# A change to a kernel

A Trainium2 kernel in raw Bass. Each change is traced through the code before it is run; then its result is given, and at the end why.

## The inputs

From the reference program:

~~~python
kernel_name = 'mk_gnn_resnorm_d4_gnn_r8_d2a9d0'
~~~

The reference program's inputs, by name, type and shape:

~~~text
x: float32 [512, 512]
src: int32 [16384]
dst: int32 [16384]
edge_weight: float32 [16384]
L0_gnn_Wqkv: float32 [1536, 512]
L0_gnn_bqkv: float32 [1536]
L0_gnn_Wo: float32 [512, 512]
L0_gnn_bo: float32 [512]
L0_gnn_W1: float32 [512, 512]
L0_gnn_b1: float32 [512]
L0_gnn_g1: float32 [512]
L0_gnn_beta1: float32 [512]
L0_gnn_g2: float32 [512]
L0_gnn_beta2: float32 [512]
L1_gnn_wc: float32 [512, 512]
L1_gnn_wn: float32 [512, 512]
L1_gnn_bias: float32 [512]
L2_gnn_Wq: float32 [512, 512]
L2_gnn_bq: float32 [512]
L2_gnn_Wk: float32 [512, 512]
L2_gnn_bk: float32 [512]
L2_gnn_Wv: float32 [512, 512]
L2_gnn_bv: float32 [512]
L2_gnn_Wo: float32 [512, 512]
L2_gnn_bo: float32 [512]
L2_gnn_W1: float32 [512, 1024]
L2_gnn_b1: float32 [1024]
L2_gnn_W2: float32 [1024, 512]
L2_gnn_b2: float32 [512]
L2_gnn_g1: float32 [512]
L2_gnn_be1: float32 [512]
L2_gnn_g2: float32 [512]
L2_gnn_be2: float32 [512]
L3_gnn_W: float32 [512, 1024]
L3_gnn_b: float32 [512]
~~~

## The kernel

This version passes the check below. Parts that the changes do not touch are left out, as marked.

~~~python
import concourse.bass as bass
from concourse import mybir
from contextlib import ExitStack
FP32 = mybir.dt.float32
BF16 = mybir.dt.bfloat16
FP16 = mybir.dt.float16
I32 = mybir.dt.int32
ALU = mybir.AluOpType
ACT = mybir.ActivationFunctionType
AX = mybir.AxisListType
P = 128
N = 512
D = 512
NB = N // P
H = 8
HD = D // H
E_ = 16384
NT = E_ // P
NG = NT // 2
WIN = 32
NWIN = N // WIN
GI = 4
NI = NG // GI
NEG = -1000000000.0
# ... lines 25 to 30 stand in the diff
        order.append(((stage,) + tuple(index), engine))
    for b in range(NB):
        add("QT", (b,), "A")
# ... lines 34 to 50 stand in the diff
    for b in range(NB):
        add("WO", (b,), "D")
# ... lines 53 to 67 left out
    for b in range(NB):
        add("KT2", (b,), "A")
    for b in range(NB):
# ... lines 71 to 79 stand in the diff
        add("WO2", (b,), "D")
    for b in range(NB):
# ... lines 82 to 98 left out
EMPTIED = {}
for _k, (_name, _engine) in enumerate(ORDER):
    EMPTIED[_name] = (_engine, 1 + sum(e == _engine for _, e in ORDER[:_k]))
VECTORS_0 = ["bv0", "bo0", "b10", "g10", "be10", "g20", "be20"]
VECTORS_2 = ["bv2", "bo2", "b22", "g12", "be12", "g22", "be22"]
def gnn_program(nc, a, out):
    ctx = ExitStack()
    with ctx:
        def sb(name, shape, dt=FP32):
            return ctx.enter_context(nc.sbuf_tensor(name, shape, dt))
        def sem(name):
            return ctx.enter_context(nc.semaphore(name))
        key_dram = nc.dram_tensor("key_scratch", [NT, P], FP32, kind="Internal").ap()
        X = sb("X", [P, NB, D])
        XT = sb("XT", [P, NB, N])
        HH = sb("HH", [P, NB, D])
        RB = sb("RB", [P, NB, D])
        QB = sb("QB", [P, NB, N])
        KB = sb("KB", [P, NB, N])
        VB = sb("VB", [P, NB, D])
        WA = sb("WA", [P, 3, NB, D])
        WB = sb("WB", [P, NB, D])
        WC = sb("WC", [P, NB, D])
# ... lines 122 to 136 stand in the diff
        ident = sb("ident", [P, P])
        ones_row = sb("ones_row", [1, P])
# ... lines 139 to 143 left out
        nmax = sb("nmax", [P, H * NB])
# ... lines 145 to 153 left out
        row = sb("row", [1, 4 * P])
        hf = HH[:, :, :].rearrange("p b n -> p (b n)")
# ... lines 156 to 175 stand in the diff
        ring = bank[4:8]
        group_bank = [bank[i][:, 0:NB * 2 * WIN].rearrange("p (b k n) -> p b k n", b=NB, k=2) for i in range(2)]
        loads = {}
        def load_sem(name):
            loads[name] = sem("ld_" + name)
            return loads[name]
        ring_full = sem("ring_full")
        act_emptied = sem("act_emptied")
        dve_emptied = sem("dve_emptied")
# ... lines 185 to 193 left out
        zeroed = sem("zeroed")
        diag_set = sem("diag_set")
        compared = sem("compared")
        flags_done = sem("flags_done")
# ... lines 198 to 203 left out
        group_folded = sem("group_folded")
        group_added = sem("group_added")
        bias_built = sem("bias_built")
        count_built = sem("count_built")
# ... lines 208 to 213 stand in the diff
        out_taken = sem("out_taken")
        stats_ready = sem("stats_ready")
# ... lines 216 to 220 left out
        centered = sem("centered")
        soft_exp = sem("soft_exp")
        soft_sum = sem("soft_sum")
# ... lines 224 to 230 stand in the diff
            eng.wait_ge(act_emptied if engine == "A" else dve_emptied, count)
        def wait_full(eng, name):
            eng.wait_ge(ring_full, POS[name] + 1)
        def bank_of(name):
            return ring[POS[name] % R]
        def blocks(w):
            return w.rearrange("(k p) n -> p k n", p=P)
# ... lines 238 to 242 left out
        slot = {v: i for i, v in enumerate(VECTORS_0)} | {v: i for i, v in enumerate(VECTORS_2)} | \
            {"bias1": 7, "b3": 8}
        @block.sync
        def _(sp):
            def load(name, dst, src):
                sp.dma_start(dst, src).then_inc(loads[name], 16)
# ... lines 249 to 256 left out
            sp.wait_ge(key_ready, 1)
            sp.dma_start(key_dram, nat[:, 3, :]).then_inc(key_stored, 16)
            load("wk0", WA[:, 1, :, :], blocks(a["wqkv0"][:, D:2 * D]))
            sp.wait_ge(key_stored, 16)
            flat = key_dram.rearrange("t e -> (t e)")
            for c in range(4):
                load(f"key{c}", G[:, c * 4096:(c + 1) * 4096], flat[c * 4096:(c + 1) * 4096].partition_broadcast(P))
# ... lines 264 to 294 stand in the diff
            sp.wait_ge(out_stored, 16 * NB)
        @block.gpsimd
        def _(pool):
            steps = [0]
            def link(ins):
                steps[0] += 1
                ins.then_inc(pool_step, 1)
                pool.wait_ge(pool_step, steps[0])
# ... lines 303 to 305 left out
            pool.memset(ones_row[:, :], 1.0).then_inc(consts, 1)
# ... lines 307 to 314 left out
            pool.memset(A_SD[:, :, :], 0.0).then_inc(zeroed, 1)
            link(pool.memset(W_SD[:, :, :], NEG))
# ... lines 317 to 331 stand in the diff
                with pool.Fori(0, NI) as i:
                    for q in range(GI):
# ... lines 334 to 341 left out
            pool.engine_nop().then_inc(count_built, 1)
            def resid(out_, x_, vector):
                pool.tensor_tensor(out_, x_, vec[:, slot[vector], :], ALU.add).then_inc(resid_ready, 1)
            pool.wait_ge(bias_built, 1)
            pool.wait_ge(loads["x"], 16)
            pool.wait_ge(loads["bo0"], 16)
            pool.wait_ge(loads["be20"], 16)
# ... lines 349 to 356 stand in the diff
                pool.wait_ge(h_ready, b + 1)
                resid(RB[:, b, :], HH[:, b, :], "b10")
            pool.wait_ge(loads["bias1"], 16)
            for b in range(NB):
                pool.wait_ge(x_ready, b + 1)
                resid(RB[:, b, :], X[:, b, :], "bias1")
            pool.wait_ge(loads["bo2"], 16)
# ... lines 364 to 378 stand in the diff
                resid(VB[:, b, :], X[:, b, :], "be22")
            pool.wait_ge(loads["b22"], 16)
# ... lines 381 to 387 left out
        def _(act):
            act.wait_ge(loads["col"], 16)
            act.activation(q0s[:, 0, :], col[:, 0, :], ACT.Copy, scale=SCALE).then_inc(act_step, 1)
            act.activation(q0s[:, 1, :], col[:, 2, :], ACT.Copy, scale=SCALE).then_inc(act_step, 1)
            act.wait_ge(act_step, 2)
            def evac(name, dst, bias=None, scale=1.0, func=ACT.Identity, src=None):
                wait_full(act, name)
                src = bank_of(name)[:, :] if src is None else src(bank_of(name))
                if bias is None:
                    ins = act.activation(dst, src, ACT.Copy, scale=scale)
                else:
                    ins = act.activation(dst, src, func, bias=bias, scale=scale)
                ins.then_inc(act_emptied, 1)
            def turned(name, dst, b):
                evac(name, dst[:, :, b * P:(b + 1) * P], src=lambda t: t[:, :].rearrange("p (k n) -> p k n", k=NB))
            n_std = [0]
            def std():
                act.wait_ge(stats_ready, n_std[0] + 1)
                k = n_std[0] % 2
                act.activation(sd[:, k, :], mv[:, k, 1:2], ACT.Sqrt, bias=eps[:, :]).then_inc(std_ready, 1)
                n_std[0] += 1
            for b in range(NB):
# ... lines 410 to 415 stand in the diff
                act.activation(cnt_g[:, q % 2, :, :], group_bank[q % 2][:, :, 0, :], ACT.Copy).then_inc(count_ready, 1)
            act.wait_ge(base_ready, 1)
# ... lines 418 to 422 left out
            with act.Else():
                with act.Fori(0, NWIN) as w:
                    with act.Fori(0, NI) as i:
                        for q in range(GI):
                            take_counts(w * NG + i * GI + q, q)
            for b in range(NB):
# ... lines 429 to 436 stand in the diff
            for h in range(H):
                for b in range(NB):
                    if h + 1 < H:
                        exp0(h + 1, b)
# ... lines 441 to 447 stand in the diff
                std()
                turned(("HT", b), XT, b)
# ... lines 450 to 458 left out
            for b in range(NB):
                turned(("X2T", b), XT, b)
            for b in range(NB):
# ... lines 462 to 479 stand in the diff
            for b in range(NB):
                turned(("OT2", b), XT, b)
# ... lines 482 to 495 left out
        def _(dve):
            steps = [0]
            def link(ins):
                steps[0] += 1
                ins.then_inc(dve_step, 1)
                dve.wait_ge(dve_step, steps[0])
# ... lines 502 to 506 left out
            dve.scalar_tensor_tensor(out=nat[:, 3, :], in0=nat[:, 1, :], scalar=float(N), in1=nat[:, 0, :],
                                     op0=ALU.mult, op1=ALU.add).then_inc(key_ready, 1)
            dve.tensor_reduce(mm[:, 0:1], nat[:, 1, :], AX.X, ALU.min).then_inc(tile_ranges, 1)
            dve.tensor_reduce(mm[:, 1:2], nat[:, 1, :], AX.X, ALU.max).then_inc(tile_ranges, 1)
# ... lines 511 to 518 left out
            link(dve.tensor_reduce(base_row[:, NG:NG + 1], row[:, 3 * P:3 * P + NG], AX.X, ALU.max))
            dve.tensor_scalar(wide_i[:, :], base_row[:, NG:NG + 1], float(WIN - 1), None,
# ... lines 521 to 572 stand in the diff
                for j in range(2):
                    ins = dve.tensor_scalar(oh[:, pair, j, :], iota_n[:, :], srcT[:, bass.ds(t + j, 1)], None,
# ... lines 575 to 613 stand in the diff
            link_sem = sem("dve_link")
            count = [0]
            def link(ins):
                count[0] += 1
                ins.then_inc(link_sem, 1)
                dve.wait_ge(link_sem, count[0])
            for b in range(NB):
# ... lines 621 to 645 stand in the diff
                    dve.wait_ge(count_built, 1)
                    dve.tensor_reduce(cnt_s[:, :], A_SD[:, :, :], AX.X, ALU.add).then_inc(degree_ready, 1)
                    wait_emptied(dve, ("AD", NB - 1))
                    dve.tensor_reduce(cnt_d[:, :], A_DS[:, :, :], AX.X, ALU.add).then_inc(degree_ready, 1)
# ... lines 650 to 653 left out
            dve.wait_ge(exp_done, H * NB)
            link(dve.reciprocal(rsum[:, :], psum_of[:, :]))
            by_row = rsum[:, :].rearrange("p (h b) -> p b h", b=NB)
            for b in range(NB):
                dve.wait_ge(out_full, b + 1)
# ... lines 659 to 706 left out
            dve.wait_ge(loads["bv2"], 16)
            for b in range(NB):
# ... lines 709 to 741 stand in the diff
                dve.wait_ge(resid_ready, 4 * NB + b + 1)
                take(("WO2", b), HH[:, b, :], RB[:, b, :])
                norm_affine(HH[:, b, :], HH[:, b, :], "g12", vec[:, slot["be12"], :], None).then_inc(h_ready, 1)
# ... lines 745 to 756 left out
        def _(pe):
            def claim(name):
                k = POS[name]
                if k >= R:
                    wait_emptied(pe, ORDER[k - R][0])
                return bank_of(name)
            def product(name, lhs, rhs_, n_k=NB):
                t = claim(name)
                for k in range(n_k):
                    last = nc.tensor.matmul(t[:, :], lhs(k), rhs_(k), start=(k == 0), stop=(k == n_k - 1))
                last.then_inc(ring_full, 1)
            def turn(name, block_of):
                t = claim(name)
                for k in range(NB):
                    last = nc.tensor.transpose(t[:, k * P:(k + 1) * P], block_of(k), ident[:, :])
                last.then_inc(ring_full, 1)
            def cols(t, k, b):
                return t[:, k, b * P:(b + 1) * P]
            pe.wait_ge(consts, 6)
            pe.wait_ge(tile_ranges, 2)
            for k in range(2):
                last = nc.tensor.matmul(bank[3][0:1, k * P:(k + 1) * P], mm[:, k:k + 1], ident[:, :], start=True,
                                        stop=True)
            last.then_inc(ranges_turned, 1)
            pe.wait_ge(loads["ew"], 16)
            for k in range(4):
                last = nc.tensor.transpose(bank[2][:, k * P:(k + 1) * P], nat[:, k, :], ident[:, :])
            last.then_inc(edges_turned, 1)
# ... lines 785 to 787 left out
            pe.wait_ge(loads["xT"], 16)
            pe.wait_ge(loads["wq0"], 16)
            for b in range(NB):
                product(("QT", b), lambda k: cols(WA[:, 0, :, :], k, b), lambda k: XT[:, k, :])
            pe.wait_ge(loads["wk0"], 16)
# ... lines 793 to 800 stand in the diff
                pe.wait_ge(group_folded, g + 1)
                pe.wait_ge(group_added, g + 1)
# ... lines 803 to 809 stand in the diff
                        last = nc.tensor.matmul(gb[:, b, 1, :], src1, rhs[:, s, t, 3, :], start=False,
                                                stop=(j == 1))
                last.then_inc(group_full, 1)
# ... lines 813 to 819 left out
            with pe.Else():
                with pe.Fori(0, NWIN) as w:
                    with pe.Fori(0, NI // 2) as ii:
# ... lines 823 to 863 stand in the diff
            pe.wait_ge(loads["wo0"], 16)
# ... lines 865 to 867 left out
            pe.wait_ge(loads["w10"], 16)
# ... lines 869 to 875 left out
            pe.wait_ge(loads["wcn"], 32)
# ... lines 877 to 887 left out
            for b in range(NB):
                pe.wait_ge(x_ready, NB + b + 1)
                turn(("X2T", b), lambda k: cols(X, b, k))
# ... lines 891 to 932 stand in the diff
            pe.wait_ge(loads["wo2"], 16)
# ... lines 934 to 940 left out
            pe.wait_ge(loads["w12a"], 16)
            pe.wait_ge(loads["w12b"], 16)
            for f in range(2 * NB):
                w1 = WC if f < NB else W_SD
                product(("FT", f), lambda k: cols(w1, k, f % NB), lambda k: XT[:, k, :])
# ... lines 946 to 952 stand in the diff
                    pe.wait_ge(x_ready, 2 * NB + b + 1)
# ... lines 954 to 966 stand in the diff
           L2_gnn_W2, L2_gnn_b2, L2_gnn_g1, L2_gnn_be1, L2_gnn_g2, L2_gnn_be2, L3_gnn_W, L3_gnn_b):
# ... lines 968 to 970 left out
    def turned(w):
        return np.ascontiguousarray(np.asarray(w).T)
# ... lines 973 to 993 left out
~~~

## The check

Each version is built for the chip and then run in the instruction-level simulator with its race detector on. The run must end, and the outputs must be finite and agree with the reference within bounds. A version can fail by a data race, a semaphore race, a deadlock, NaN or inf, wrong values, a read of memory that it has not written, or a refusal by the build. The simulator fills memory that was never written with NaN and refuses most reads of bytes that still belong to an earlier tile.

## Change 1, to the kernel above

~~~diff
--- before.py
+++ after.py
@@ -25,6 +25,9 @@
 EPS = 1e-05
 SCALE = HD ** -0.5
 R = 4
+NU = 2 * NB
+UN = N // 2
+UNIT_HEADS = [0, 2, 4, 6, 1, 3, 5, 7]
 def ring_order():
     order = []
     def add(stage, index, engine):
@@ -34,17 +37,16 @@
     for b in range(NB):
         add("KT", (b,), "A")
     for b in range(NB):
-        add("V", (b,), "D")
-    for b in range(NB):
-        add("BD", (b,), "D")
-    for b in range(NB):
-        add("AD", (b,), "A")
-    for b in range(NB):
-        add("S", (0, b), "D")
+        add("V", (b,), "A")
     for h in range(H):
         for b in range(NB):
-            if h + 1 < H:
-                add("S", (h + 1, b), "D")
+            add("S", (h, b), "A")
+    for b in range(NB):
+        add("BD", (b,), "D")
+    for b in range(NB):
+        add("AD", (b,), "A")
+    for h in range(H):
+        for b in range(NB):
             add("PT", (h, b), "AD"[b % 2])
     for b in range(NB):
         add("OT", (b,), "A")
@@ -71,9 +73,9 @@
         add("QT2", (b,), "A")
     for b in range(NB):
         add("V2", (b,), "D")
-    for m in range(NB):
-        for h in range(H):
-            add("ST", (m, h), "A")
+    for u in range(NU):
+        for p in range(H // 2):
+            add("ST", (u, p), "A")
     for b in range(NB):
         add("OT2", (b,), "A")
     for b in range(NB):
@@ -122,15 +124,18 @@
         A_SD = sb("A_SD", [P, NB, N])
         W_SD = sb("W_SD", [P, NB, N])
         G = sb("G", [P, E_])
-        probs = G[:, 0:8 * N].rearrange("p (b n) -> p b n", b=8)
-        probsT = G[:, 4096:8192].rearrange("p (s m n) -> p s m n", s=2, m=NB)
+        probs = G[:, :].rearrange("p (k n) -> p k n", n=N)
+        wqkv2 = G[:, 0:6144].rearrange("p (w k n) -> p w k n", w=3, k=NB)
         wcn = G[:, 8192:12288].rearrange("p (w k n) -> p w k n", w=2, k=NB)
-        A_DS = G[:, 12288:14336].rearrange("p (k n) -> p k n", k=NB)
-        B_DS = G[:, 14336:16384].rearrange("p (k n) -> p k n", k=NB)
-        sT = G[:, 0:8192].rearrange("p (s h n) -> p s h n", s=2, h=H)
-        max_tree = G[:, 8192:10240].rearrange("p (h n) -> p h n", h=4)
-        sum_tree = G[:, 10240:12288].rearrange("p (h n) -> p h n", h=4)
+        w22 = G[:, 12288:16384].rearrange("p (k n) -> p k n", k=2 * NB)
+        sT = G[:, 0:8192].rearrange("p (s h n) -> p s h n", s=4, h=H)
+        max_tree = G[:, 8192:9216].rearrange("p (h n) -> p h n", h=4)
+        sum_tree = G[:, 9216:11264].rearrange("p (s h n) -> p s h n", s=2, h=4)
+        share = G[:, 11264:11520]
         FT = G[:, 0:4096].rearrange("p (f n) -> p f n", f=2 * NB)
+        A_DS = WA[:, 0, :, :]
+        B_DS = WA[:, 1, :, :]
+        probsT = [XT, WA[:, 2, :, :]]
         vec = sb("vec", [P, 9, D])
         col = sb("col", [P, 6, NB])
         q0s = sb("q0s", [P, 2, NB])
@@ -156,20 +161,20 @@
         src_i = hf[:, 0:128].bitcast(I32)
         dst_i = hf[:, 128:256].bitcast(I32)
         nat = hf[:, 256:768].rearrange("p (k e) -> p k e", k=4)
-        tr = sb("tr", [P, 4, NT + 2])
+        tr = sb("tr", [P, 4, NT + 4])
         srcT, dstT, ewT, keyT = (tr[:, k, :] for k in range(4))
         later_mask = hf[:, 768:1024]
-        junk = hf[:, 1024:1280].bitcast(BF16).rearrange("p (s e) -> p s e", s=2)
-        later = hf[:, 1280:1408]
-        dstrel = hf[:, 1408:1536]
-        w_rest = hf[:, 1536:1664]
-        parts = hf[:, 1664:1856].bitcast(BF16).rearrange("p (t k) -> p t k", k=3)
-        iota_w = hf[:, 1856:1872].bitcast(FP16)
-        mm = hf[:, 1872:1874]
-        base_bc = hf[:, 1874:1874 + NG]
+        later = hf[:, 1024:1152]
+        w_rest = hf[:, 1152:1280]
+        dstrel = hf[:, 1280:1280 + NT + 2 * GI]
+        parts = hf[:, 1416:1416 + 3 * (NT + 2 * GI) // 2].bitcast(BF16).rearrange("p (t k) -> p t k", k=3)
+        iota_w = hf[:, 1620:1636].bitcast(FP16)
+        mm = hf[:, 1636:1638]
+        base_bc = hf[:, 1638:1638 + NG]
         rf = RB[:, :, :].rearrange("p b n -> p (b n)")
-        oh = rf[:, 0:1024].bitcast(BF16).rearrange("p (g t n) -> p g t n", g=2, t=2)
+        junk = rf[:, 0:1024].bitcast(BF16).rearrange("p (s e) -> p s e", s=2 * GI)
         rhs = rf[:, 1024:2048].bitcast(BF16).rearrange("p (s t k n) -> p s t k n", s=2, t=2 * GI, k=4)
+        oh = X[:, :, :].rearrange("p b n -> p (b n)").bitcast(BF16).rearrange("p (g t n) -> p g t n", g=4, t=2)
         iota_n = sb("iota_n", [P, N], FP16)
         cnt_g = sb("cnt_g", [P, 2, NB, WIN])
         bank = [ctx.enter_context(nc.psum_tensor(f"bank{i}", [P, 512], FP32)) for i in range(8)]
@@ -208,6 +213,7 @@
         dve_step = sem("dve_step")
         act_step = sem("act_step")
         pool_step = sem("pool_step")
+        row_max = sem("row_max")
         exp_done = sem("exp_done")
         out_full = sem("out_full")
         head_done = sem("head_done")
@@ -224,7 +230,7 @@
         soft_ready = sem("soft_ready")
         notadj_ready = sem("notadj_ready")
         out_stored = sem("out_stored")
-        NADJ = sb("NADJ", [P, N])
+        NADJ = sb("NADJ", [P, 2, UN])
         block = ctx.enter_context(nc.Block())
         def wait_emptied(eng, name):
             engine, count = EMPTIED[name]
@@ -264,31 +270,29 @@
                 if c == 0:
                     load("wv0", WA[:, 2, :, :], blocks(a["wqkv0"][:, 2 * D:3 * D]))
                     load("bv0", vec[:, slot["bv0"], :], a["bqkv0"][2 * D:3 * D].partition_broadcast(P))
-            load("x", X[:, :, :], blocks(a["x"]))
             load("wo0", WB[:, :, :], blocks(a["wo0"]))
             load("w10", WC[:, :, :], blocks(a["w10"]))
             for v in VECTORS_0[1:] + ["bias1", "b3"]:
                 load_vector(v)
-            sp.wait_ge(flags_done, 1)
-            sp.dma_start(wcn[:, 0, :, :], blocks(a["wc"])).then_inc(loads["wcn"], 16)
-            sp.dma_start(wcn[:, 1, :, :], blocks(a["wn"])).then_inc(loads["wcn"], 16)
-            wait_full(sp, ("V", NB - 1))
-            for k, w in enumerate(("wq2", "wk2", "wv2")):
-                sp.dma_start(WA[:, k, :, :], blocks(a[w])).then_inc(loads["wqkv2"], 16)
+            sp.wait_ge(bias_built, 1)
+            load("x", X[:, :, :], blocks(a["x"]))
             wait_full(sp, ("BD", NB - 1))
             load("w12b", W_SD[:, :, :], blocks(a["w12"][:, D:2 * D]))
+            wait_full(sp, ("PT", H - 1, NB - 1))
+            sp.dma_start(wcn[:, 1, :, :], blocks(a["wn"])).then_inc(loads["wcn"], 16)
+            sp.dma_start(wcn[:, 0, :, :], blocks(a["wc"])).then_inc(loads["wcn"], 16)
+            for k, w in enumerate(("wq2", "wk2", "wv2")):
+                sp.dma_start(wqkv2[:, k, :, :], blocks(a[w])).then_inc(loads["wqkv2"], 16)
             wait_full(sp, ("WO", NB - 1))
             load("wo2", WB[:, :, :], blocks(a["wo2"]))
+            load("w3a", WA[:, 1, :, :], blocks(a["w3"][0:D, :]))
+            load("w3b", WA[:, 2, :, :], blocks(a["w3"][D:2 * D, :]))
+            load("w22", w22, a["w22"].rearrange("(k p) n -> p k n", p=P))
             wait_full(sp, ("W1", NB - 1))
             load("w12a", WC[:, :, :], blocks(a["w12"][:, 0:D]))
             sp.wait_ge(x_ready, NB)
             for v in VECTORS_2:
                 load_vector(v)
-            wait_full(sp, ("V2", NB - 1))
-            load("w22", WA[:, 0:2, :, :], a["w22"].rearrange("(g k p) n -> p g k n", p=P, k=NB))
-            load("w3a", WA[:, 2, :, :], blocks(a["w3"][0:D, :]))
-            wait_full(sp, ("WO2", NB - 1))
-            load("w3b", WB[:, :, :], blocks(a["w3"][D:2 * D, :]))
             for b in range(NB):
                 sp.wait_ge(h_ready, 2 * NB + b + 1)
                 sp.dma_start(out[b * P:(b + 1) * P, :], HH[:, b, :]).then_inc(out_stored, 16)
@@ -317,15 +321,17 @@
             for b in range(NB):
                 pool.affine_select(out=W_SD[:, b, :], in_=W_SD[:, b, :], compare_op=ALU.not_equal, fill=0.0,
                                    base=b * P, pattern=[[-1, N]], channel_multiplier=1).then_inc(diag_set, 1)
+            for ap_ in (dstrel[:, NT:NT + 2 * GI], parts[:, NT:NT + 2 * GI, :]):
+                pool.memset(ap_, 0.0).then_inc(zeroed, 1)
             pool.iota(window_i[:, :], pattern=[[WIN, NWIN]], base=0, channel_multiplier=0).then_inc(zeroed, 1)
-            pool.memset(tr[:, :, NT:NT + 2], 0.0).then_inc(zeroed, 1)
+            pool.memset(tr[:, :, NT:NT + 4], 0.0).then_inc(zeroed, 1)
             def add_counts(g, q, base):
                 pool.wait_ge(count_ready, g + 1)
                 pool.wait_ge(group_added, g + 2)
                 win = A_SD[:, :, bass.ds(base, WIN)]
                 pool.tensor_tensor(win, win, cnt_g[:, q % 2, :, :], ALU.add).then_inc(group_added, 1)
             pool.wait_ge(base_ready, 1)
-            pool.wait_ge(zeroed, 3)
+            pool.wait_ge(zeroed, 5)
             pool.engine_nop().then_inc(group_added, 2)
             wide = pool.value_load(wide_i[0:1, 0:1], min_val=0, max_val=1)
             with pool.If(wide < 1):
@@ -349,8 +355,6 @@
             for b in range(NB):
                 resid(RB[:, b, :], X[:, b, :], "bo0")
             for b in range(NB):
-                if b == 0:
-                    pool.wait_ge(head_done, H)
                 resid(QB[:, b, :], X[:, b, :], "be20")
             pool.wait_ge(loads["b10"], 16)
             for b in range(NB):
@@ -364,15 +368,14 @@
             for b in range(NB):
                 pool.wait_ge(x_ready, NB + b + 1)
                 resid(RB[:, b, :], X[:, b, :], "bo2")
-            for m in range(NB):
-                pool.wait_ge(soft_exp, m + 1)
-                if m:
-                    pool.wait_ge(soft_ready, m)
-                s = sT[:, m % 2, :, :]
-                link(pool.tensor_tensor(sum_tree[:, :, :], s[:, 0:4, :], s[:, 4:8, :], ALU.add))
-                link(pool.tensor_tensor(sum_tree[:, 0:2, :], sum_tree[:, 0:2, :], sum_tree[:, 2:4, :], ALU.add))
-                pool.tensor_tensor(sum_tree[:, 0, :], sum_tree[:, 0, :], sum_tree[:, 1, :],
-                                   ALU.add).then_inc(soft_sum, 1)
+            for u in range(NU):
+                pool.wait_ge(soft_exp, u + 1)
+                if u >= 2:
+                    pool.wait_ge(soft_ready, u - 1)
+                e, t = sT[:, u % 4, :, :], sum_tree[:, u % 2, :, :]
+                link(pool.tensor_tensor(t, e[:, 0:4, :], e[:, 4:8, :], ALU.add))
+                link(pool.tensor_tensor(t[:, 0:2, :], t[:, 0:2, :], t[:, 2:4, :], ALU.add))
+                pool.tensor_tensor(t[:, 0, :], t[:, 0, :], t[:, 1, :], ALU.add).then_inc(soft_sum, 1)
             pool.wait_ge(loads["be22"], 16)
             pool.wait_ge(out_full, 2 * NB)
             for b in range(NB):
@@ -410,6 +413,14 @@
                 evac(("QT", b), QB[:, b, :], bias=q0s[:, 0, b:b + 1], scale=SCALE)
             for b in range(NB):
                 evac(("KT", b), KB[:, b, :], bias=col[:, 1, b:b + 1])
+            for b in range(NB):
+                evac(("V", b), VB[:, b, :])
+            for h in range(H):
+                for b in range(NB):
+                    k = h * NB + b
+                    if k % 8 == 0:
+                        act.wait_ge(compared, 2 * GI + (k // 8 + 1) * (NT // 4))
+                    evac(("S", h, b), probs[:, k, :])
             def take_counts(g, q):
                 act.wait_ge(group_full, g + 1)
                 act.wait_ge(group_added, g + 1)
@@ -429,8 +440,8 @@
                 evac(("AD", b), A_DS[:, b, :])
             def exp0(h, b):
                 k = h * NB + b
-                act.wait_ge(dve_emptied, EMPTIED[("S", h, b)][1])
-                act.activation(probs[:, k % 8, :], probs[:, k % 8, :], ACT.Exp, bias=nmax[:, k:k + 1], scale=-1.0,
+                act.wait_ge(row_max, k + 1)
+                act.activation(probs[:, k, :], probs[:, k, :], ACT.Exp, bias=nmax[:, k:k + 1], scale=-1.0,
                                accum_out=psum_of[:, k:k + 1]).then_inc(exp_done, 1)
             for b in range(NB):
                 exp0(0, b)
@@ -441,7 +452,7 @@
                     if b % 2 == 0:
                         if b == 0 and h >= 2:
                             act.wait_ge(head_done, h - 1)
-                        turned(("PT", h, b), probsT[:, h % 2, :, :], b)
+                        turned(("PT", h, b), probsT[h % 2], b)
             for b in range(NB):
                 turned(("OT", b), XT, b)
             for b in range(NB):
@@ -462,18 +473,17 @@
                 evac(("KT2", b), KB[:, b, :], bias=col[:, 3, b:b + 1])
             for b in range(NB):
                 evac(("QT2", b), QB[:, b, :], bias=q0s[:, 1, b:b + 1], scale=SCALE)
-            def exp2(m):
-                s = sT[:, m % 2, :, :]
-                act.wait_ge(centered, m + 1)
-                act.activation(s, s, ACT.Exp).then_inc(soft_exp, 1)
-            for m in range(NB):
-                for h in range(H):
-                    if m >= 2 and h == 0:
-                        act.wait_ge(head_done, H + m - 1)
-                    evac(("ST", m, h), sT[:, m % 2, h, :])
-                if m:
-                    exp2(m - 1)
-            exp2(NB - 1)
+            def exp2(u):
+                act.wait_ge(centered, u + 1)
+                act.activation(sT[:, u % 4, :, :], sT[:, u % 4, :, :], ACT.Exp).then_inc(soft_exp, 1)
+            for u in range(NU):
+                if u >= 4:
+                    act.wait_ge(head_done, H + u - 4)
+                for p in range(H // 2):
+                    evac(("ST", u, p), sT[:, u % 4, 2 * p:2 * p + 2, :].rearrange("p h n -> p (h n)"))
+                if u:
+                    exp2(u - 1)
+            exp2(NU - 1)
             for b in range(NB):
                 act.wait_ge(out_full, NB + b + 1)
                 act.activation(HH[:, b, :], bank[b][:, :], ACT.Copy).then_inc(out_taken, 1)
@@ -521,52 +531,45 @@
                               ALU.is_gt).then_inc(base_ready, 1)
             dve.wait_ge(edges_turned, 1)
             link(dve.tensor_copy(tr[:, :, 0:NT], bank[2][:, :].rearrange("p (k t) -> p k t", k=4)))
-            link(dve.tensor_copy(parts[:, :, 0], ewT[:, 0:NT]))
-            link(dve.tensor_tensor(w_rest, ewT[:, 0:NT], parts[:, :, 0], ALU.subtract))
-            link(dve.tensor_copy(parts[:, :, 1], w_rest))
-            link(dve.tensor_tensor(w_rest, w_rest, parts[:, :, 1], ALU.subtract))
-            link(dve.tensor_copy(parts[:, :, 2], w_rest))
+            link(dve.tensor_copy(parts[:, 0:NT, 0], ewT[:, 0:NT]))
+            link(dve.tensor_tensor(w_rest, ewT[:, 0:NT], parts[:, 0:NT, 0], ALU.subtract))
+            link(dve.tensor_copy(parts[:, 0:NT, 1], w_rest))
+            link(dve.tensor_tensor(w_rest, w_rest, parts[:, 0:NT, 1], ALU.subtract))
+            link(dve.tensor_copy(parts[:, 0:NT, 2], w_rest))
             dve.wait_ge(base_spread, 1)
             link(dve.tensor_copy(base_bc, bank[3][:, 2 * P:2 * P + NG]))
             dve.wait_ge(consts, 6)
-            dve.engine_nop().then_inc(compared, 2)
+            dve.engine_nop().then_inc(compared, 2 * GI)
             for c in range(4):
                 dve.wait_ge(loads[f"key{c}"], 16)
                 with dve.Fori(0, NI // 4) as i:
-                    for q in range(GI):
-                        t = i * (2 * GI) + (c * (NT // 4) + 2 * q)
-                        for j, width in ((0, 2 * P), (1, P)):
-                            dve.wait_ge(compared, t + (j + 1))
-                            dve.scalar_tensor_tensor(
-                                out=junk[:, j, 0:width], in0=G[:, bass.ds(t * P + j * P, width)],
-                                scalar=keyT[:, bass.ds(t + j, 1)], in1=later_mask[:, 0:width],
-                                op0=ALU.is_equal, op1=ALU.mult, accum_out=later[:, bass.ds(t + j, 1)]).then_inc(compared, 1)
-            dve.wait_ge(compared, NT + 2)
+                    t0 = i * (2 * GI) + c * (NT // 4)
+                    dve.wait_ge(compared, t0 + 2 * GI)
+                    for j in range(2 * GI):
+                        width = P * (2 - j % 2)
+                        dve.scalar_tensor_tensor(
+                            out=junk[:, j, 0:width], in0=G[:, bass.ds((t0 + j) * P, width)],
+                            scalar=keyT[:, bass.ds(t0 + j, 1)], in1=later_mask[:, 0:width],
+                            op0=ALU.is_equal, op1=ALU.mult,
+                            accum_out=later[:, bass.ds(t0 + j, 1)]).then_inc(compared, 1)
+            dve.wait_ge(compared, NT + 2 * GI)
             link(dve.tensor_scalar(later, later, 0.0, None, ALU.is_equal))
-            dve.tensor_tensor(parts, parts, later.rearrange("p (t k) -> p t k", k=1).broadcast_to([P, NT, 3]),
+            now = parts[:, 0:NT, :]
+            dve.tensor_tensor(now, now, later.rearrange("p (t k) -> p t k", k=1).broadcast_to([P, NT, 3]),
                               ALU.mult).then_inc(flags_done, 1)
             dve.wait_ge(flags_done, 1)
-            dve.wait_ge(loads["bv0"], 16)
-            for b in range(NB):
-                wait_full(dve, ("V", b))
-                dve.tensor_tensor(VB[:, b, :], bank_of(("V", b))[:, :], vec[:, slot["bv0"], :],
-                                  ALU.add).then_inc(dve_emptied, 1)
             dve.wait_ge(diag_set, NB)
-            dve.wait_ge(zeroed, 3)
+            dve.wait_ge(zeroed, 5)
             dve.engine_nop().then_inc(group_folded, 2)
-            def build_rhs(turn, slot_, i):
-                t0 = i * 2 * GI
-                if turn is not None:
-                    dve.wait_ge(group_folded, turn * GI + 2)
-                eq = rhs[:, slot_, :, 0, :]
-                rel = dstrel[:, bass.ds(t0, 2 * GI)].rearrange("p (t k) -> p t k", k=1)
-                dve.tensor_tensor(eq, iota_w.rearrange("p (k n) -> p k n", k=1).broadcast_to([P, 2 * GI, WIN]),
-                                  rel.broadcast_to([P, 2 * GI, WIN]), ALU.is_equal).then_inc(rhs_part, 1)
-                return eq
-            def scale_rhs(slot_, i):
+            def build_rhs(slot_, i, count):
                 t0 = i * 2 * GI
                 eq = rhs[:, slot_, :, 0:1, :]
+                rel = dstrel[:, bass.ds(t0, 2 * GI)].rearrange("p (t k) -> p t k", k=1)
                 w = parts[:, bass.ds(t0, 2 * GI), :].rearrange("p t (k n) -> p t k n", n=1)
+                dve.tensor_tensor(rhs[:, slot_, :, 0, :],
+                                  iota_w.rearrange("p (k n) -> p k n", k=1).broadcast_to([P, 2 * GI, WIN]),
+                                  rel.broadcast_to([P, 2 * GI, WIN]), ALU.is_equal).then_inc(rhs_part, 1)
+                dve.wait_ge(rhs_part, count)
                 dve.tensor_tensor(rhs[:, slot_, :, 1:4, :], eq.broadcast_to([P, 2 * GI, 3, WIN]),
                                   w.broadcast_to([P, 2 * GI, 3, WIN]), ALU.mult).then_inc(rhs_ready, 1)
             def onehots(t, pair):
@@ -575,39 +578,39 @@
                                             ALU.is_equal)
                 ins.then_inc(onehot_ready, 1)
             def sweep(g0, r0, base_of):
+                build_rhs(0, 0, r0 + 1)
                 onehots(0, 0)
+                onehots(2, 1)
                 with dve.Fori(0, NI // 2) as ii:
                     for s in range(2):
                         i = ii * 2 + s
-                        turn = r0 + i
-                        build_rhs(turn, s, i)
-                        dve.wait_ge(rhs_part, turn + 1)
-                        scale_rhs(s, i)
                         for q in range(GI):
                             g = i * GI + q
+                            if q == 1:
+                                build_rhs(1 - s, i + 1, r0 + (i + 2))
                             base = base_of(g)
                             win = W_SD[:, :, bass.ds(base, WIN)]
+                            onehots(g * 2 + 4, (q + 2) % 4)
                             dve.wait_ge(count_ready, g0 + g + 1)
                             dve.scalar_tensor_tensor(out=win, in0=cnt_g[:, q % 2, :, :], scalar=0.0, in1=win,
                                                      op0=ALU.is_equal, op1=ALU.mult).then_inc(bias_cleared, 1)
-                            onehots(g * 2 + 2, (q + 1) % 2)
                             dve.wait_ge(bias_cleared, g0 + g + 1)
                             dve.tensor_tensor(win, win, group_bank[q % 2][:, :, 1, :],
                                               ALU.add).then_inc(group_folded, 1)
                             dve.wait_ge(group_folded, g0 + g + 3)
             wide = dve.value_load(wide_i[0:1, 0:1], min_val=0, max_val=1)
             with dve.If(wide < 1):
-                dve.tensor_tensor(dstrel.rearrange("p (g j) -> p g j", j=2),
+                dve.tensor_tensor(dstrel[:, 0:NT].rearrange("p (g j) -> p g j", j=2),
                                   dstT[:, 0:NT].rearrange("p (g j) -> p g j", j=2),
                                   base_bc.rearrange("p (g j) -> p g j", j=1).broadcast_to([P, NG, 2]),
                                   ALU.subtract).then_inc(dve_step, 1)
                 dve.wait_ge(dve_step, steps[0] + 1)
                 sweep(0, 0, lambda g: dve.value_load(base_i[0:1, bass.ds(g, 1)], min_val=0, max_val=N - WIN))
             with dve.Else():
-                dve.tensor_copy(dstrel, dstT[:, 0:NT]).then_inc(dve_step, 1)
+                dve.tensor_copy(dstrel[:, 0:NT], dstT[:, 0:NT]).then_inc(dve_step, 1)
                 dve.wait_ge(dve_step, steps[0] + 1)
                 with dve.Fori(0, NWIN) as w:
-                    sweep(w * NG, w * NI, lambda g: w * WIN)
+                    sweep(w * NG, w * (NI + 1), lambda g: w * WIN)
                     dve.tensor_scalar(dstrel, dstrel, float(WIN), None, ALU.subtract).then_inc(dve_step, 1)
                     dve.wait_ge(dve_step, w + (steps[0] + 2))
             dve.engine_nop().then_inc(bias_built, 1)
@@ -621,25 +624,23 @@
                 wait_full(dve, ("BD", b))
                 dve.tensor_copy(B_DS[:, b, :], bank_of(("BD", b))[:, :]).then_inc(dve_emptied, 1)
             dve.wait_ge(dve_emptied, EMPTIED[("BD", NB - 1)][1])
-            def scores(h, b):
+            def row_least(h, b):
                 k = h * NB + b
-                if k >= 8:
-                    wait_full(dve, ("PT", (k - 8) // NB, (k - 8) % NB))
-                wait_full(dve, ("S", h, b))
-                dve.tensor_tensor_reduce(out=probs[:, k % 8, :], in0=bank_of(("S", h, b))[:, :], in1=B_DS[:, b, :],
+                dve.tensor_tensor_reduce(out=probs[:, k, :], in0=probs[:, k, :], in1=B_DS[:, b, :],
                                          scale=-1.0, scalar=3.0e38, op0=ALU.add, op1=ALU.min,
-                                         accum_out=nmax[:, k:k + 1]).then_inc(dve_emptied, 1)
-            for b in range(NB):
-                scores(0, b)
+                                         accum_out=nmax[:, k:k + 1]).then_inc(row_max, 1)
+            wait_emptied(dve, ("S", H - 1, NB - 1))
+            for b in range(NB):
+                row_least(0, b)
             for h in range(H):
                 for b in range(NB):
                     if h + 1 < H:
-                        scores(h + 1, b)
+                        row_least(h + 1, b)
                     if b % 2:
                         if b == 1 and h >= 2:
                             dve.wait_ge(head_done, h - 1)
                         wait_full(dve, ("PT", h, b))
-                        dve.tensor_copy(probsT[:, h % 2, :, b * P:(b + 1) * P],
+                        dve.tensor_copy(probsT[h % 2][:, :, b * P:(b + 1) * P],
                                         bank_of(("PT", h, b))[:, :].rearrange("p (k n) -> p k n", k=NB)
                                         ).then_inc(dve_emptied, 1)
                 if h == 1:
@@ -709,33 +710,35 @@
                 wait_full(dve, ("V2", b))
                 dve.tensor_tensor(VB[:, b, :], bank_of(("V2", b))[:, :], vec[:, slot["bv2"], :],
                                   ALU.add).then_inc(dve_emptied, 1)
-            def center(m):
-                s = sT[:, m % 2, :, :]
-                if m:
-                    dve.wait_ge(centered, m)
-                wait_emptied(dve, ("ST", m, H - 1))
-                link(dve.tensor_tensor(max_tree[:, :, :], s[:, 0:4, :], s[:, 4:8, :], ALU.max))
+            def center(u):
+                x = sT[:, u % 4, :, :]
+                if u:
+                    dve.wait_ge(centered, u)
+                wait_emptied(dve, ("ST", u, H // 2 - 1))
+                link(dve.tensor_tensor(max_tree[:, :, :], x[:, 0:4, :], x[:, 4:8, :], ALU.max))
                 link(dve.tensor_tensor(max_tree[:, 0:2, :], max_tree[:, 0:2, :], max_tree[:, 2:4, :], ALU.max))
                 link(dve.tensor_tensor(max_tree[:, 0, :], max_tree[:, 0, :], max_tree[:, 1, :], ALU.max))
-                dve.tensor_tensor(s, s, max_tree[:, 0:1, :].broadcast_to([P, H, N]),
+                dve.tensor_tensor(x, x, max_tree[:, 0:1, :].broadcast_to([P, H, UN]),
                                   ALU.subtract).then_inc(centered, 1)
-            def weigh(m):
-                s = sT[:, m % 2, :, :]
-                dve.wait_ge(soft_sum, m + 1)
-                link(dve.reciprocal(max_tree[:, 1, :], sum_tree[:, 0, :]))
-                link(dve.scalar_tensor_tensor(out=max_tree[:, 1, :], in0=A_DS[:, m, :], scalar=0.0,
-                                              in1=max_tree[:, 1, :], op0=ALU.is_gt, op1=ALU.mult))
-                if m:
-                    dve.wait_ge(head_done, H + m)
-                dve.tensor_scalar(NADJ[:, :], A_DS[:, m, :], 0.0, 1.0 / H, ALU.is_equal,
+            def weigh(u):
+                e = sT[:, u % 4, :, :]
+                edges = A_DS[:, u // 2, u % 2 * UN:(u % 2 + 1) * UN]
+                if u >= 2:
+                    dve.wait_ge(head_done, H + u - 2)
+                dve.tensor_scalar(NADJ[:, u % 2, :], edges, 0.0, 1.0 / H, ALU.is_equal,
                                   ALU.mult).then_inc(notadj_ready, 1)
-                dve.tensor_tensor(s, s, max_tree[:, 1:2, :].broadcast_to([P, H, N]), ALU.mult).then_inc(soft_ready, 1)
-                dve.wait_ge(soft_ready, m + 1)
-            for m in range(NB):
-                center(m)
-                if m:
-                    weigh(m - 1)
-            weigh(NB - 1)
+                dve.wait_ge(soft_sum, u + 1)
+                link(dve.reciprocal(share, sum_tree[:, u % 2, 0, :]))
+                link(dve.scalar_tensor_tensor(out=share, in0=edges, scalar=0.0, in1=share, op0=ALU.is_gt,
+                                              op1=ALU.mult))
+                dve.tensor_tensor(e, e, share.rearrange("p (h n) -> p h n", h=1).broadcast_to([P, H, UN]),
+                                  ALU.mult).then_inc(soft_ready, 1)
+                dve.wait_ge(soft_ready, u + 1)
+            for u in range(NU + 2):
+                if u < NU:
+                    center(u)
+                if u >= 2:
+                    weigh(u - 2)
             for v in ("g12", "be12", "g22"):
                 dve.wait_ge(loads[v], 16)
             for b in range(NB):
@@ -793,8 +796,19 @@
             for b in range(NB):
                 product(("KT", b), lambda k: cols(WA[:, 1, :, :], k, b), lambda k: XT[:, k, :])
             pe.wait_ge(loads["wv0"], 16)
-            for b in range(NB):
-                product(("V", b), lambda k: cols(XT, k, b), lambda k: WA[:, 2, k, :])
+            pe.wait_ge(loads["bv0"], 16)
+            for b in range(NB):
+                t = claim(("V", b))
+                nc.tensor.matmul(t[:, :], ones_row[:, :], vec[0:1, slot["bv0"], :], start=True, stop=False)
+                for k in range(NB):
+                    last = nc.tensor.matmul(t[:, :], cols(XT, k, b), WA[:, 2, k, :], start=False, stop=(k == NB - 1))
+                last.then_inc(ring_full, 1)
+            wait_emptied(pe, ("KT", NB - 1))
+            for h in range(H):
+                r = slice((h % 2) * HD, (h % 2 + 1) * HD)
+                for b in range(NB):
+                    nc.tensor.matmul(claim(("S", h, b))[:, :], QB[r, h // 2, b * P:(b + 1) * P], KB[r, h // 2, :],
+                                     start=True, stop=True).then_inc(ring_full, 1)
             def group(g, oh_count, turn_count, q, s):
                 pe.wait_ge(onehot_ready, oh_count)
                 pe.wait_ge(rhs_ready, turn_count)
@@ -803,7 +817,7 @@
                 gb = group_bank[q % 2]
                 for b in range(NB):
                     for j in range(2):
-                        src1 = oh[:, q % 2, j, b * P:(b + 1) * P]
+                        src1 = oh[:, q, j, b * P:(b + 1) * P]
                         t = 2 * q + j
                         nc.tensor.matmul(gb[:, b, :, :], src1, rhs[:, s, t, 0:2, :], start=(j == 0), stop=False)
                         nc.tensor.matmul(gb[:, b, 1, :], src1, rhs[:, s, t, 2, :], start=False, stop=False)
@@ -823,41 +837,29 @@
                         for s in range(2):
                             i = ii * 2 + s
                             for q in range(GI):
-                                group(w * NG + i * GI + q, w * (NG + 1) + i * GI + (q + 1), w * NI + i + 1, q, s)
+                                group(w * NG + i * GI + q, w * (NG + 2) + i * GI + (q + 1), w * (NI + 1) + i + 1, q, s)
             pe.wait_ge(bias_built, 1)
             for b in range(NB):
                 turn(("BD", b), lambda k: cols(W_SD, k, b))
             pe.wait_ge(count_built, 1)
             for b in range(NB):
                 turn(("AD", b), lambda k: cols(A_SD, k, b))
-            wait_emptied(pe, ("KT", NB - 1))
-            def score(h, b):
-                r = slice((h % 2) * HD, (h % 2 + 1) * HD)
-                t = claim(("S", h, b))
-                nc.tensor.matmul(t[:, :], QB[r, h // 2, b * P:(b + 1) * P], KB[r, h // 2, :], start=True,
-                                 stop=True).then_inc(ring_full, 1)
-            for b in range(NB):
-                score(0, b)
             wait_emptied(pe, ("V", NB - 1))
             for h in range(H):
                 for b in range(NB):
-                    if h + 1 < H:
-                        score(h + 1, b)
                     pe.wait_ge(exp_done, h * NB + b + 1)
-                    turn(("PT", h, b), lambda k: cols(probs, (h * NB + b) % 8, k))
+                    turn(("PT", h, b), lambda k: cols(probs, h * NB + b, k))
                 wait_emptied(pe, ("PT", h, NB - 2))
                 wait_emptied(pe, ("PT", h, NB - 1))
                 for b in range(NB):
                     for m in range(NB):
                         last = nc.tensor.matmul(bank[b][:, h * HD:(h + 1) * HD],
-                                                probsT[:, h % 2, m, b * P:(b + 1) * P],
+                                                probsT[h % 2][:, m, b * P:(b + 1) * P],
                                                 VB[:, m, h * HD:(h + 1) * HD], start=(m == 0), stop=(m == NB - 1))
                     if h == H - 1:
                         last.then_inc(out_full, 1)
                 if h < H - 1:
                     last.then_inc(head_done, 1)
-            pe.wait_ge(out_full, NB)
-            pe.nop().then_inc(head_done, 1)
             for b in range(NB):
                 pe.wait_ge(out_taken, b + 1)
                 turn(("OT", b), lambda k: cols(HH, b, k))
@@ -891,42 +893,47 @@
             wait_emptied(pe, ("X2T", NB - 1))
             pe.wait_ge(loads["wqkv2"], 48)
             for b in range(NB):
-                product(("KT2", b), lambda k: cols(WA[:, 1, :, :], k, b), lambda k: XT[:, k, :])
-            for b in range(NB):
-                product(("QT2", b), lambda k: cols(WA[:, 0, :, :], k, b), lambda k: XT[:, k, :])
-            for b in range(NB):
-                product(("V2", b), lambda k: cols(XT, k, b), lambda k: WA[:, 2, k, :])
-            def heads_out(m):
-                pe.wait_ge(notadj_ready, m + 1)
-                pe.wait_ge(soft_ready, m + 1)
-                for b in range(NB):
+                product(("KT2", b), lambda k: cols(wqkv2[:, 1, :, :], k, b), lambda k: XT[:, k, :])
+            for b in range(NB):
+                product(("QT2", b), lambda k: cols(wqkv2[:, 0, :, :], k, b), lambda k: XT[:, k, :])
+            for b in range(NB):
+                product(("V2", b), lambda k: cols(XT, k, b), lambda k: wqkv2[:, 2, k, :])
+            def heads_out(u):
+                m = u // 2
+                pe.wait_ge(notadj_ready, u + 1)
+                pe.wait_ge(soft_ready, u + 1)
+                for j in range(2):
+                    b = u % 2 * 2 + j
+                    n = slice(j * P, (j + 1) * P)
                     def others(start, stop):
-                        return nc.tensor.matmul(bank[b][:, :], NADJ[:, b * P:(b + 1) * P], VB[:, m, :], start=start,
+                        return nc.tensor.matmul(bank[b][:, :], NADJ[:, u % 2, n], VB[:, m, :], start=start,
                                                 stop=stop, skip_group_check=True)
                     if m < NB - 1:
                         others(m == 0, False)
-                    for h in range(H):
-                        last = nc.tensor.matmul(bank[b][:, h * HD:(h + 1) * HD], sT[:, m % 2, h, b * P:(b + 1) * P],
+                    for i, h in enumerate(UNIT_HEADS):
+                        last = nc.tensor.matmul(bank[b][:, h * HD:(h + 1) * HD], sT[:, u % 4, i, n],
                                                 VB[:, m, h * HD:(h + 1) * HD], start=False, stop=False,
                                                 skip_group_check=True)
                     if m == NB - 1:
                         others(False, True).then_inc(out_full, 1)
                 if m < NB - 1:
                     last.then_inc(head_done, 1)
-            for m in range(NB):
-                for h in range(H):
-                    if m == 0 and h % 2 == 0:
-                        wait_emptied(pe, ("KT2", NB - 1))
-                        wait_emptied(pe, ("QT2", NB - 1))
-                    r = slice((h % 2) * HD, (h % 2 + 1) * HD)
-                    t = claim(("ST", m, h))
-                    nc.tensor.matmul(t[:, :], KB[r, h // 2, m * P:(m + 1) * P], QB[r, h // 2, :], start=True,
-                                     stop=True).then_inc(ring_full, 1)
-                if m == 1:
+            wait_emptied(pe, ("KT2", NB - 1))
+            wait_emptied(pe, ("QT2", NB - 1))
+            for u in range(NU + 3):
+                if u < NU:
+                    m, n = u // 2, slice(u % 2 * UN, (u % 2 + 1) * UN)
+                    for p in range(H // 2):
+                        t = claim(("ST", u, p))
+                        for i, h in enumerate(UNIT_HEADS[2 * p:2 * p + 2]):
+                            r = slice((h % 2) * HD, (h % 2 + 1) * HD)
+                            last = nc.tensor.matmul(t[:, i * UN:(i + 1) * UN], KB[r, h // 2, m * P:(m + 1) * P],
+                                                    QB[r, h // 2, n], start=True, stop=True)
+                        last.then_inc(ring_full, 1)
+                if u == 3:
                     wait_emptied(pe, ("V2", NB - 1))
-                if m:
-                    heads_out(m - 1)
-            heads_out(NB - 1)
+                if u >= 3:
+                    heads_out(u - 3)
             for b in range(NB):
                 pe.wait_ge(out_taken, NB + b + 1)
                 turn(("OT2", b), lambda k: cols(HH, b, k))
@@ -946,7 +953,7 @@
             wait_emptied(pe, ("FT", 2 * NB - 1))
             pe.wait_ge(loads["w22"], 16)
             for b in range(NB):
-                product(("FF", b), lambda k: cols(FT, k, b), lambda k: WA[:, k // NB, k % NB, :], n_k=2 * NB)
+                product(("FF", b), lambda k: cols(FT, k, b), lambda k: w22[:, k, :], n_k=2 * NB)
             pe.wait_ge(loads["w3a"], 16)
             for b in range(NB + 1):
                 if b < NB:
@@ -954,13 +961,13 @@
                     turn(("X3T", b), lambda k: cols(X, b, k))
                 if b:
                     wait_emptied(pe, ("X3T", b - 1))
-                    product(("Z1", b - 1), lambda k: cols(XT, k, b - 1), lambda k: WA[:, 2, k, :])
+                    product(("Z1", b - 1), lambda k: cols(XT, k, b - 1), lambda k: WA[:, 1, k, :])
             for b in range(NB):
                 product(("NST", b), lambda k: cols(X, k, b), lambda k: A_SD[:, k, :])
             wait_emptied(pe, ("NST", NB - 1))
             pe.wait_ge(loads["w3b"], 16)
             for b in range(NB):
-                product(("Z2", b), lambda k: cols(QB, k, b), lambda k: WB[:, k, :])
+                product(("Z2", b), lambda k: cols(QB, k, b), lambda k: WA[:, 2, k, :])
 def kernel(x, src, dst, edge_weight, L0_gnn_Wqkv, L0_gnn_bqkv, L0_gnn_Wo, L0_gnn_bo, L0_gnn_W1, L0_gnn_b1,
            L0_gnn_g1, L0_gnn_beta1, L0_gnn_g2, L0_gnn_beta2, L1_gnn_wc, L1_gnn_wn, L1_gnn_bias, L2_gnn_Wq,
            L2_gnn_bq, L2_gnn_Wk, L2_gnn_bk, L2_gnn_Wv, L2_gnn_bv, L2_gnn_Wo, L2_gnn_bo, L2_gnn_W1, L2_gnn_b1,
~~~

### Trace

1. The hunks, in diff order:
 - Constants NU=8, UN=256, UNIT_HEADS. Ring order: V on ACT, all S before BD and AD, ST by (u, p).
 - G views: 32 probs slots, wqkv2, w22, 4-slot sT, smaller trees, share. A_DS, B_DS and probsT move to WA and XT.
 - hf offsets: dstrel and parts get tails. junk sits in RB, oh in X, tr is NT+4 wide.
 - Semaphore row_max; NADJ [P,2,256].
 - SP load order and gates. Pool: five zeroed increments, QB's head_done wait gone, soft sums per unit.
 - ACT: V and S evacuation, exp0, exp2 per unit. DVE: compare loop, sweep, row_least, center, weigh.
 - PE: V bias by matmul, early S, oh[:, q], no head_done nop, units, w22/w3 operands.

2. Layout. dstrel is 1280 to 1416 (136 columns). parts takes 3*136/2=204 words, 1416 to 1620; iota_w ends at 1636, mm at 1638, base_bc (64) at 1702, below 2048. junk is 8*256 bf16 = 1024 words of RB, and rhs keeps the other half. oh is 4*2*512 bf16 = 2048 words, exactly X. SBUF growth is 32 bytes in tr; NADJ keeps its size.

3. Padding. The last `build_rhs(1 - s, i + 1, ...)` has i=15, t0=128, and reads dstrel and parts 128 to 135. The last `onehots(g * 2 + 4, ...)` has g=63 and reads srcT 130 and 131. Are they written first? Pool memsets both tails and tr's four columns. With A_SD and window_i that makes five increments, and DVE does `dve.wait_ge(zeroed, 5)` before the sweep. Every byte is initialised.

4. Compare loop. The nop makes compared 8. First trip: t0=0, waits 8. Chunk 1, i=2: t0=48, waits 56. Last: t0=120, waits 128, then the final wait is NT+8=136. Each wait covers the previous trip's eight junk slots. An even tile reads 2P inside its pair, so j=6 stays in its chunk.

5. S evacuation overwrites G. `act.wait_ge(compared, 2 * GI + (k // 8 + 1) * (NT // 4))`: k=0 waits 40, k=8 waits 72, k=24 waits 136. Eight 512-word slots are one 4096-word chunk, so each chunk is read before it is replaced. Does DVE need ACT or PE for those compares, making a cycle? It needs edges_turned and the base rows; the edge transposes stand ahead of QT on PE. The code between them is left out and unchanged. No cycle in the printed code.

6. Sweep counts. onehots(0,0) and onehots(2,1) give 2, then one per group, so group g waits g+1 and finds its data in pair g%4. Pair (q+2)%4, rewritten at g, was last read by group g-2; DVE had already waited on count_ready for g-1, and the Trainium skill's tensor page has MATMULs completing in program order. rhs slot 1-s is rebuilt at q=1 of turn i, after count_ready for that turn's q=0, so turn i-1's readers are done. rhs_part: build 0 is r0+1, turn 0 gives r0+2, turn 15 r0+17. Each window therefore adds NI+1=17 and NG+2=66, as r0 and PE's Else arguments say.

7. X is overwritten by load x. SP waits bias_built, incremented by an engine_nop behind the last sweep. The final group's count_ready shows PE has read oh, and the last prefetched one-hots precede several waited DVE instructions. QB's removed head_done wait: resid into QB follows bias_built, and every S matmul precedes the groups on PE, so QB's readers are finished.

8. V. `matmul(..., ones_row, vec[0:1, ...], start=True, stop=False)` has K=1, output [128,512], one bank; four accumulating products follow without start. PE waits bv0 and consts≥6. Bias-plus-product is the old value; ACT copies it. The removed DVE V increments match the ring's A label, so EMPTIED recomputes consistently.

9. Softmax of layer 0. DVE waits for the last S evacuation, writes probs in place and increments row_max; exp0 waits k+1; PE waits exp_done. With 32 slots nothing is reused. probsT[0]=XT and probsT[1]=WA[2] were read by QT/KT/V before PT on PE. Head h≥2 waits head_done h-1, which is head h-2. OT's evacuation into XT follows all attention matmuls on PE.

10. Loads. wqkv2 and wcn land after the last PT transpose, when probs has no reader left. w3a replaces B_DS and w3b replaces probsT[1] after WO, which follows both. w22 occupies 12288 to 16384, which trees and share (ending at 11520) do not touch. A_DS in WA[0] is not reloaded.

11. head_done without the nop: is the layer 2 base off by one? Layer 0 now gives 7, unit 0 makes 8. ACT at u=4 waits H+0=8, unit 0, the slot it reuses; u=7 waits 11, unit 3. weigh(2) waits 8, unit 0, for NADJ; weigh(7) waits 13, unit 5, and units 0 to 5 supply exactly 7+6=13. The new formulas already subtract the nop. Left-out lines cannot be checked.

12. Layer 2 data. ST(0) lands over wqkv2, but V2's matmuls precede it on PE. A pair such as heads 0 and 2 shares the same 64 rows, so one bank does not get two row tiles; the second start clears bits, not data, by the PSUM page of the Trainium skill, and neither half accumulates. sT index i matches UNIT_HEADS[i] on both sides. Unit u writes banks u%2*2 and the next: start comes at u=0 for banks 0,1 and u=1 for 2,3; u=6,7 give out_full 4 in b order. sum_tree[u%2] waits soft_ready u-1, i.e. unit u-2; share is guarded by the soft_ready wait.

13. Cycle check on units. ACT's ST(4) needs heads_out(0), issued in PE's trip u=3 after ST(3), whose claims need only ST(2)'s evacuation. heads_out(0) needs weigh(0), after center(2), with exp(0) done in ACT's trip 1. At u=7: heads_out(3) in trip 6, weigh(3) after center(5), itself waiting on heads_out(1) from trip 4. All precede. The tail u=8,9,10 runs units 5,6,7.

14. Forecast: no fault found. The riskiest new access is S evacuation into G while keys are compared, closed by the compared wait of step 5. Next is the head_done base, which step 11 closes. The residue is in left-out lines that may use zeroed or head_done.

Verdict before the run: it passes the check (chance of passing: 80 in 100).

### Result

The version passed the check.

## Why change 1 passed

A near version failed with a semaphore race:

~~~text
SemaphoreRace: PE (I-4778) increments semaphore 132:head_done from 14 to 15 and is not ordered after DVE (I-2968)'s wait for it >= 14, which can be met by PE (I-4757) (incremented it to 14) and also by this update: on hardware the wait may pass after either.
~~~

From that version to this one:

~~~diff
--- before.py
+++ after.py
@@ -479,5 +479,5 @@
             for u in range(NU):
                 if u >= 4:
-                    act.wait_ge(head_done, H + u - 3)
+                    act.wait_ge(head_done, H + u - 4)
                 for p in range(H // 2):
                     evac(("ST", u, p), sT[:, u % 4, 2 * p:2 * p + 2, :].rearrange("p h n -> p (h n)"))
@@ -725,5 +725,5 @@
                 edges = A_DS[:, u // 2, u % 2 * UN:(u % 2 + 1) * UN]
                 if u >= 2:
-                    dve.wait_ge(head_done, H + u - 1)
+                    dve.wait_ge(head_done, H + u - 2)
                 dve.tensor_scalar(NADJ[:, u % 2, :], edges, 0.0, 1.0 / H, ALU.is_equal,
                                   ALU.mult).then_inc(notadj_ready, 1)
@@ -861,6 +861,4 @@
                 if h < H - 1:
                     last.then_inc(head_done, 1)
-            pe.wait_ge(out_full, NB)
-            pe.nop().then_inc(head_done, 1)
             for b in range(NB):
                 pe.wait_ge(out_taken, b + 1)
@@ -921,6 +919,4 @@
                 if m < NB - 1:
                     last.then_inc(head_done, 1)
-                else:
-                    pe.nop().then_inc(head_done, 1)
             wait_emptied(pe, ("KT2", NB - 1))
             wait_emptied(pe, ("QT2", NB - 1))
~~~

The likeliest place to break was `head_done`, which guards reuse of `NADJ`. In layer 0 heads 0 to 6 raise it to 7; units 0 to 5 raise it to 13, each increment sitting on the unit's last matmul. `weigh(7)` waits `H + u - 2` = 13, unit 5, the last reader of slot 1. Nothing increments the semaphore after that, so no later update can stand in for it.

The near version's layer-0 nop made the base 8. Unit 5 then made 14, and a bare `pe.nop().then_inc(head_done, 1)` for unit 6 made 15, while `weigh(7)` waited for 14. The message names exactly this: the increment 14 to 15 is not ordered after DVE's wait for at least 14.

The deciding rule is the Trainium skill's PSUM page: a nop is a sequencer instruction whose increment may fire while earlier matmuls are in flight, so it is no completion signal; MATMULs complete in program order. Unit 6's nop could therefore arrive before unit 5's last matmul finished, and NADJ could be rewritten under it. The earlier layer-0 nop stood behind `pe.wait_ge(out_full, NB)`, which ordered it.

On a chip. No chip run of this version is shown, and a pass in the simulator leaves that open.

The trace in hindsight. The forecast was right. Step 11 decided it: its counts 7, 8, 11 and 13 recompute correctly. It asked only whether the base was off by one, not whether some other increment could meet a wait. That second question closes because every remaining increment rides on a matmul, the order quoted in step 6. The result settles for the checker the doubt in step 11 and step 14 about left-out uses of `head_done` and `zeroed`. Step 10 rests partly on the left-out WO lines.

To carry over. When increments of a counted PE semaphore are added, removed or renumbered, check not just the count but which instruction carries each one. A nop after matmuls can fire before they complete, so a wait can be met by the wrong update.
